# A change to a kernel

A Trainium2 kernel in raw Bass. Each change is traced through the code before it is run; then its result is given, and at the end why.

## The inputs

From the reference program:

~~~python
kernel_name = 'mk_gnn_resnorm_d4_gnn_r32_5e09a2'
~~~

The reference program's inputs, by name, type and shape:

~~~text
x: float32 [3125, 128]
src: int32 [50000]
dst: int32 [50000]
edge_attr_128: float32 [50000, 128]
L0_gnn_u: float32 [1, 64]
L0_gnn_W1a: float32 [256, 256]
L0_gnn_b1a: float32 [256]
L0_gnn_W1b: float32 [256, 256]
L0_gnn_b1b: float32 [256]
L0_gnn_W2a: float32 [384, 256]
L0_gnn_b2a: float32 [256]
L0_gnn_W2b: float32 [256, 128]
L0_gnn_b2b: float32 [128]
L1_gnn_W1: float32 [128, 128]
L1_gnn_att_src1: float32 [4, 32]
L1_gnn_att_dst1: float32 [4, 32]
L1_gnn_b1: float32 [128]
L1_gnn_W2: float32 [128, 128]
L1_gnn_att_src2: float32 [1, 128]
L1_gnn_att_dst2: float32 [1, 128]
L1_gnn_b2: float32 [128]
L2_gnn_Ws0: float32 [128, 256]
L2_gnn_Wn0: float32 [128, 256]
L2_gnn_b0: float32 [256]
L2_gnn_Ws1: float32 [256, 256]
L2_gnn_Wn1: float32 [256, 256]
L2_gnn_b1: float32 [256]
L2_gnn_Ws2: float32 [256, 128]
L2_gnn_Wn2: float32 [256, 128]
L2_gnn_b2: float32 [128]
L3_gnn_mlp_w: float32 [128, 128]
L3_gnn_mlp_b: float32 [128]
L3_gnn_scale: float32 [128]
~~~

## The kernel

This version passes the check below. Parts that the changes do not touch are left out, as marked.

~~~python
from contextlib import ExitStack
import concourse.bass as bass
from concourse import mybir
F32 = mybir.dt.float32
BF16 = mybir.dt.bfloat16
I32 = mybir.dt.int32
ALU = mybir.AluOpType
ACT = mybir.ActivationFunctionType
AX_X = mybir.AxisListType.X
P = 128
N_NODES, N_EDGES, D = 3125, 50000, 128
NB = -(-N_EDGES // P)
NT = 26
NODES = NT * P
S = NB + NT - 1
G = 4
PAIRS = 4
UNROLL = 4
NG = S // G
CH = 98
NCH = 4
BCH = S // 4
# ... lines 23 to 32 stand in the diff
           "mlpT": (1, 128), "b2a": (1, 2), "sb0": (1, 2), "sb1": (1, 2)}
BIAS_ROWS = {"sb2": 128, "mlp_b": 128}
SPREAD_ROWS = {"b1a": 256, "b2b": 128, "gb1": 128, "gb2": 128, "scale": 128}
def offsets(sizes):
    at, out = 0, {}
# ... lines 38 to 44 left out
PASSES = ["mlp", "gat1", "gat2", "sage0", "sage1", "sage2", "pool"]
ROW = {"mlp": 256, "gat1": D + HEADS, "gat2": D + 1, "sage0": 128, "sage1": 256, "sage2": 128, "pool": 128}
# ... lines 47 to 54 stand in the diff
RING = 4
TABLE_PARTS = 4
NPACK = -(-NT // 4)
TERMS = (384, 448)
def fills_read(upto, who):
# ... lines 60 to 66 stand in the diff
        def sem(name):
            return ctx.enter_context(nc.semaphore(name))
        table = {k: nc.dram_tensor(f"table_{k}", (NODES, ROW[k]), F32, kind="Internal").ap() for k in PASSES}
# ... lines 70 to 80 stand in the diff
        r_sb = sb("r_sb", [P, R_COLS])
        ident = sb("ident", [P, P])
        ones = sb("ones", [P, P])
        iota_i = sb("iota_i", [P, S], I32)
        iota = sb("iota", [P, S])
        part_i = sb("part_i", [P, 1], I32)
        part = sb("part", [P, 1])
        src_idx = sb("src_idx", [P, S + 2 * G], I32)
        dst_rel = sb("dst_rel", [P, S])
# ... lines 90 to 95 stand in the diff
        gcat = {"gat1": sb("gcat1", [P, D + 2 * HEADS]), "gat2": sb("gcat2", [P, D + 2])}
        att_block = sb("att_block", [P, 2 * HEADS])
        head_mask = sb("head_mask", [P, HEADS])
        small = sb("small", [P, 8, NT * HEADS])
        stat = sb("stat", [P, 3, NT])
        inv_row = sb("inv_row", [P, NT])
        leaks = sb("leaks", [P, 2, 3, G * HEADS])
        idx_stage = sb("idx_stage", [P, PAIRS, 2 * G], I32)
        rows = sb("rows", [P, 2, G, 256])
        onehot = sb("onehot", [P, 2, G, P])
        ea_sb = sb("ea_sb", [P, 2, G, P])
        s_run = sb("s_run", [P, 2, G * P])
        w_run = sb("w_run", [P, 2, G * P])
        flat = big[:, :, :].rearrange("p a n -> p (a n)")
        def part_of_big(at, n):
            return flat[:, at:at + n]
        lo = 3 * NODES
# ... lines 113 to 138 left out
        row_b = part_of_big(8640, 4 * 2 * P // 2).bitcast(BF16).rearrange("p (q k e) -> p q k e", q=4, k=2)
        sum_T = big[:, 0:3, :]
        def sum_rows(k):
# ... lines 142 to 147 stand in the diff
        hp = y_flat[:, 2048:3072].rearrange("p (b n) -> p b n", b=2)
        hidden = h_sb[:, :, :].rearrange("p t f -> p (t f)")[:, 0:8 * COLS].rearrange("p (k u n) -> p k u n", k=2, u=4)
        flags = y_sb[0:1, :, :].rearrange("p t f -> p (t f)")
# ... lines 151 to 154 left out
        def weight(name, c, m0=0, m=None):
            n = WEIGHTS[name][1]
            at = W_AT[name] + c * n + m0
            return w_sb[:, at:at + (n - m0 if m is None else m)]
# ... lines 159 to 182 left out
        fill_done, read_by = sem("fill_done"), {"act": sem("read_by_act"), "dve": sem("read_by_dve")}
        table_written = sem("table_written")
        acc_zeroed = sem("acc_zeroed")
# ... lines 186 to 196 left out
        sums_scaled = sem("sums_scaled")
        edges_weighed, loops_weighed, loops_added, attended = (
            sem("edges_weighed"), sem("loops_weighed"), sem("loops_added"), sem("attended"))
# ... lines 200 to 209 stand in the diff
        edge_product, pre_ready, parts_ready, elu_ready = (
            sem("edge_product"), sem("pre_ready"), sem("parts_ready"), sem("elu_ready"))
# ... lines 212 to 220 left out
        def has(g, back=0):
            return not isinstance(g, int) or 0 <= g - back < NG
        def early(x, n):
            return isinstance(x, int) and x < n
        def slots(eng, slot, tail, head=2, tiles_of=None, ways=2):
            head = -(-head // UNROLL) * UNROLL
            def tiles(g, groups):
                if not tiles_of or not has(g, tiles_of[1]):
                    return [()] * groups
                values = step_values(tiles_of[0], tile_i, g - tiles_of[1], NT - 1, groups)
                return [(values[u * G:(u + 1) * G],) for u in range(groups)]
            for g in range(head):
                slot(g, g % ways, *tiles(g, 1)[0])
            with eng.Fori(head // UNROLL, NG // UNROLL) as i:
                values = tiles(i * UNROLL, UNROLL)
                for u in range(UNROLL):
                    slot(i * UNROLL + u, u % ways, *values[u])
            for g in range(NG, NG + tail):
                slot(g, g % ways, *tiles(g, 1)[0])
        def half(g, b):
            return g // 2 if isinstance(g, int) else (g - b) // 2
        def step_values(eng_type, ints, g, top, groups=1):
            return nc.values_load_multi_w_load_instructions(
# ... lines 244 to 256 stand in the diff
            sp.dma_start(edges_in[0:CH, :], edges_i).then_inc(edges_loaded, 16)
            sp.dma_start(xT[:, :], xT_in).then_inc(x_loaded, 16)
            def write_parts(to, rows_sb, per, ready):
                units = packs(per)
                for i in range(TABLE_PARTS):
                    lo, hi = (-(-len(units) * k // TABLE_PARTS) for k in (i, i + 1))
                    tiles = slice(units[lo][0], units[hi - 1][-1] + 1)
                    sp.wait_ge(*ready(hi - 1))
                    sp.dma_start(to[:, tiles, :], rows_sb[:, tiles, :]).then_inc(table_written, 16)
# ... lines 266 to 292 left out
                def slot(s, b):
                    if has(s, 1):
                        if not early(s, 3):
                            sp.wait_ge(rise_ready, n * NG + s - 2)
                        load_rows_of(neg_rows, neg_b, neg_loaded, s - 1, 1 - b)
                    if has(s):
                        if not heads:
                            load_ea(s, b, taken, n * NG)
                        else:
                            if not early(s, 2):
                                sp.wait_ge(rel_ready, n * NG + s - 1)
                            load_rows_of(rel_rows, rel_b, rel_loaded, s, b)
# ... lines 305 to 316 left out
            for u, tiles in enumerate(packs(4)):
                sp.wait_ge(x_ready, 3 * NPACK + u + 1)
# ... lines 319 to 323 left out
        @block.gpsimd
        def _(pool):
            pool.iota(iota_i[:, :], pattern=[[1, S]], base=0, channel_multiplier=0).then_inc(iotas_ready, 1)
# ... lines 327 to 335 stand in the diff
                def pair(p, par, peeled):
                    for b in range(2):
                        if not (peeled and p * 2 < n):
# ... lines 339 to 345 stand in the diff
                        for j in range(G):
                            pool.indirect_dma_start(
                                to[(2 * par + b) % n][:, j, 0:ROW[k]], None, table[k],
# ... lines 349 to 368 stand in the diff
            pe.wait_ge(below_ready, 1)
            for c in range(NCH):
                mm = pe.matmul(ps[0:NT - 1, 0, 0:1], below[0:CH, c, 0:NT - 1], ones[0:CH, 0:1],
# ... lines 372 to 376 left out
            def fill(name, u):
                n = FIRST_FILL[name] + u
                if n >= RING:
                    who = FILLS[n - RING][2]
                    pe.wait_ge(read_by[who], fills_read(n - RING + 1, who))
                return ps[:, n % RING, :]
            def row_products(name, per, width, terms, bias, wait_for=None):
                for u, tiles in enumerate(packs(per)):
                    bank = fill(name, u)
                    if wait_for:
                        wait_for(tiles)
                    for i, t in enumerate(tiles):
                        to = bank[:, i * width:(i + 1) * width]
                        for n, (act, w) in enumerate(terms):
                            mm = pe.matmul(to, act[:, pick(t)], w, start=(n == 0),
                                           stop=(n == len(terms) - 1 and bias is None))
                        if bias is not None:
                            mm = pe.matmul(to, ones[0:1, :], bias, start=False, stop=True)
                    mm.then_inc(fill_done, 1)
            def column_products(name, terms_of):
                for c in range(NCOL):
                    at = slice(c * COLS, (c + 1) * COLS)
                    for m in range(2):
                        bank = fill(name, 2 * c + m)
                        terms = terms_of(m)
                        for n, (w, act) in enumerate(terms):
                            mm = pe.matmul(bank[:, 0:COLS], w, act[:, at], start=(n == 0), stop=(n == len(terms) - 1))
                        mm.then_inc(fill_done, 1)
            def turn_rows(name, of, ready, before=0):
                for u, tiles in enumerate(packs(4)):
                    bank = fill(name, u)
                    pe.wait_ge(ready, before + u + 1)
                    for i, t in enumerate(tiles):
                        mm = pe.transpose(bank[:, i * P:(i + 1) * P], of(t), ident[:, :])
                    mm.then_inc(fill_done, 1)
# ... lines 412 to 472 left out
            for m in range(2):
                for u, tiles in enumerate(packs(4)):
                    bank = fill("mT", 7 * m + u)
# ... lines 476 to 478 left out
            for u, tiles in enumerate(packs(4)):
                bank = fill("flag", u)
                for i, t in enumerate(tiles):
                    mm = pe.transpose(bank[0:1, i * P:(i + 1) * P], mean[:, t, 2 * P:2 * P + 1], ident[:, :])
                mm.then_inc(fill_done, 1)
            pe.wait_ge(read_by["act"], fills_read(FIRST_FILL["hid0"], "act"))
# ... lines 485 to 488 left out
            def wait_for_hidden(tiles):
                pe.wait_ge(hid0_ready, 2 * -(-(tiles[-1] + 1) * P // COLS))
            row_products("out0", 4, D, [(big[:, 0, :], weight("W2b", 0)), (big[:, 1, :], weight("W2b", 1))], None,
                         wait_for_hidden)
# ... lines 493 to 504 stand in the diff
                width = SUMS[k]
                if heads:
                    pe.wait_ge(adst_ready, n + 1)
                def take(x, b):
                    pe.wait_ge(gathered[b], 16 * G * (loads_before(k) + half(x, b) + 1))
                    if not heads:
                        pe.wait_ge(ea_loaded[b], 16 * G * (NG // 2 + half(x, b) + 1))
                    if not early(x, 2):
                        pe.wait_ge(hp_ready, at + x - 1)
                    for j in range(G):
                        if heads:
                            mm = pe.transpose(ps[:, 2 + b, j * P:(j + 1) * P], rows[:, b, j, 0:D], ident[:, :])
                        else:
                            to = ps[:, b, j * P:(j + 1) * P]
# ... lines 519 to 575 left out
                def finish(x, b):
                    pe.wait_ge(turned_ready, at + x + 1)
# ... lines 578 to 584 stand in the diff
                def slot(s, b, tiles=None):
                    turn_both(s, b)
                    if has(s, 1):
                        take(s - 1, 1 - b)
                    if has(s, 1) and heads:
                        spread_logits(s - 1, 1 - b)
                    if has(s) and heads:
                        add_terms(s, b, tiles)
                    if has(s, 4):
                        finish(s - 4, b)
                slots(pe, slot, 4, head=6, tiles_of=(mybir.EngineType.PE, 0) if heads else None)
            pe.wait_ge(read_by["act"], fills_read(FIRST_FILL["gT"], "act"))
            softmax_pass("gat1")
            turn_rows("gT", lambda t: y_sb[:, t, :], g1_ready)
            pe.wait_ge(read_by["act"], fills_read(FIRST_FILL["h2"], "act"))
            row_products("h2", 3, D + 2, [(big[:, 3, :], gcat["gat2"][:, :])], None)
# ... lines 601 to 645 stand in the diff
            softmax_pass("pool")
            for u, tiles in enumerate(packs(4)):
                bank = fill("last", 2 * u)
# ... lines 649 to 651 left out
                mm.then_inc(fill_done, 1)
                bank = fill("last", 2 * u + 1)
                pe.wait_ge(read_by["act"], fills_read(FIRST_FILL["last"] + 2 * u + 1, "act"))
                for i, t in enumerate(tiles):
                    to = bank[:, i * D:(i + 1) * D]
                    pe.matmul(to, xT[:, pick(t)], weight("mlpT", 0), start=True, stop=False)
                    mm = pe.matmul(to, ones[0:1, :], bias_row("mlp_b"), start=False, stop=True)
                mm.then_inc(fill_done, 1)
        @block.scalar
        def _(act):
            links = [0]
            def link(ins):
                links[0] += 1
                ins.then_inc(act_link, 1)
                act.wait_ge(act_link, links[0])
# ... lines 667 to 672 stand in the diff
                n = FIRST_FILL[name] + u
                act.wait_ge(fill_done, n + 1)
                return ps[:, n % RING, :]
            def copy_rows(name, per, width, to, func=ACT.Copy):
                for u, tiles in enumerate(packs(per)):
                    bank = filled(name, u)[:, 0:len(tiles) * width].rearrange("p (t f) -> p t f", f=width)
                    act.activation(to[:, tiles[0]:tiles[-1] + 1, 0:width], bank, func).then_inc(read_by["act"], 1)
            def copy_turned(name, to):
                for u, tiles in enumerate(packs(4)):
                    bank = filled(name, u)
                    act.activation(to[:, tiles[0] * P:(tiles[-1] + 1) * P], bank[:, 0:len(tiles) * P], ACT.Copy)\
                       .then_inc(read_by["act"], 1)
# ... lines 685 to 729 left out
            for c in range(NCOL):
                for m in range(2):
                    u = 2 * c + m
                    bank = filled("hid0", u)
# ... lines 734 to 737 left out
                    act.activation(pos_node(u % 4), bank[:, 0:COLS], ACT.Relu, bias=weight("b2a", 0)[:, m:m + 1])\
                       .then_inc(read_by["act"], 1)
                    low_exp(u)
            def norm(n):
                for u in range(NPACK):
                    act.wait_ge(centered, (n - 1) * NPACK + u + 1)
                    at = pack_columns(u)
                    act.activation(spare[:, at], y_flat[:, at], ACT.Square).then_inc(squared, 1)
                act.wait_ge(var_ready, n)
                act.activation(stat[:, 1, :], stat[:, 2, :], ACT.Sqrt).then_inc(rooted, 1)
# ... lines 748 to 754 stand in the diff
                extra = 2 * heads if heads else D
                def make_logits(x, b):
# ... lines 757 to 763 left out
                def copy_turned_sums(x, b):
                    act.wait_ge(turn_done, at + x + 1)
                    if not early(x, 2):
                        act.wait_ge(summed, base[k] + x - 1)
# ... lines 768 to 780 left out
                def slot(s, b):
                    if has(s, 3):
                        square_distances(k, s - 3, 1 - b, last_rel)
                    if has(s, 4):
                        copy_turned_sums(s - 4, b)
                    if has(s, 1) and heads:
                        make_logits(s - 1, 1 - b)
                    if has(s, 3):
                        mark_edges(n, s - 3, 1 - b)
                    if has(s, 2):
                        exponentials(s - 2, b)
# ... lines 792 to 797 left out
            for step in range(NPACK + 1):
                if step < NPACK:
                    at = pack_columns(step)
                    act.wait_ge(attended, step + 1)
                    act.activation(spare[:, at], y_flat[:, at], ACT.Relu, scale=-1.0).then_inc(negative_ready, 1)
# ... lines 803 to 811 left out
            def relu_columns(name, bias, to):
                for c in range(NCOL):
                    for m in range(2):
# ... lines 815 to 821 stand in the diff
            norm(3)
            softmax_pass("pool")
            for u, tiles in enumerate(packs(4)):
                at = pack_columns(u)
                act.activation(xT[:, at], filled("last", 2 * u)[:, 0:len(tiles) * P], ACT.Copy).then_inc(read_by["act"], 1)
                act.activation(y_flat[:, at], filled("last", 2 * u + 1)[:, 0:len(tiles) * D], ACT.Relu)\
                   .then_inc(read_by["act"], 1)
            norm(4)
        @block.vector
        def _(dve):
            links = [0]
            def link(ins):
# ... lines 834 to 839 stand in the diff
            link(dve.tensor_copy(part[:, :], part_i[:, :]))
            link(dve.tensor_scalar(ident[:, :], iota[:, 0:P], part[:, 0:1], None, ALU.is_equal))
# ... lines 842 to 900 left out
            dve.tensor_copy(bc[:, :], filled("Wc", 2)[0:1, 0:256]).then_inc(read_by["dve"], 1)
            dve.tensor_copy(gcat["gat1"][:, D:D + 2 * HEADS], filled("att", 0)[:, 0:2 * HEADS])\
               .then_inc(read_by["dve"], 1)
            dve.tensor_copy(gcat["gat2"][:, D:D + 2], filled("att", 1)[:, 0:2]).then_inc(read_by["dve"], 1)
            dve.tensor_copy(gcat["gat1"][:, 0:D], weight("gW1", 0))
            link(dve.tensor_copy(gcat["gat2"][:, 0:D], weight("gW2", 0)))
            def zero(k, what):
                dve.memset(what, 0.0).then_inc(acc_zeroed, 1)
                dve.wait_ge(acc_zeroed, PASSES.index(k) + 1)
            def make_onehot(k, g, b, values):
                dve.tensor_tensor(onehot[:, b], iota[:, 0:P].unsqueeze(1).to_broadcast([P, G, P]),
                                  values[:, bass.ds(g * G, G)].unsqueeze(2).to_broadcast([P, G, P]),
                                  ALU.is_equal).then_inc(onehot_ready, 1)
# ... lines 914 to 920 stand in the diff
                return add
            def accumulate(k, g, tiles, bank_of, acc):
                add = adding(k, g, tiles, bank_of, acc)
                for j in range(G):
                    add(j)
            dve.wait_ge(rows_stored, 128)
            mean = sum_rows("mlp")
            dve.wait_ge(table_written, 16 * TABLE_PARTS)
            link(dve.memset(pos_part[:, :, :, 256:257], 1.0))
            def mlp_slot(g, b, tiles=None):
                if isinstance(g, int) and g == 3:
                    dve.wait_ge(acc_zeroed, 1)
                if has(g, 3):
                    dve.wait_ge(summed, g - 2)
                    add = adding("mlp", g - 3, tiles, lambda j: ps[:, 4 + j, 0:SUMS["mlp"]].unsqueeze(1),
                                 lambda t: mean[:, bass.ds(t, 1), :])
# ... lines 937 to 962 left out
            link(dve.tensor_tensor(mean, mean, inv_row[:, :].unsqueeze(2).to_broadcast([P, NT, SUMS["mlp"]]),
                                   ALU.mult))
# ... lines 965 to 979 left out
            def per_node(a):
                return a.unsqueeze(2).to_broadcast([P, a.shape[1], D])
            def of_pack(u):
                return slice(packs(4)[u][0], packs(4)[u][-1] + 1)
            def bank_rows(name, u):
                return filled(name, u)[:, 0:len(packs(4)[u]) * D].rearrange("p (t f) -> p t f", f=D)
# ... lines 986 to 1017 left out
                dve.tensor_tensor(y_sb[:, of_pack(u), :], bank_rows("out0", u), x_sb[:, of_pack(u), :], ALU.add)\
# ... lines 1019 to 1034 left out
            def softmax_pass(k):
# ... lines 1036 to 1106 left out
                def slot(s, b, tiles=None):
# ... lines 1108 to 1133 left out
                    if has(s, 3):
                        run_weights(s - 3, 1 - b)
                    add(3)
# ... lines 1137 to 1143 stand in the diff
                m = NT * heads
                def sm(i):
                    return small[:, i, 0:m].rearrange("p (t h) -> p t h", t=NT)
                total, top = acc[:, :, D:D + heads], acc[:, :, D + heads:D + 2 * heads]
# ... lines 1148 to 1164 left out
                first = n * NPACK
                def over(a, u):
# ... lines 1167 to 1175 left out
                def add_loop(u):
                    dve.wait_ge(edges_weighed, first + u + 1)
                    dve.wait_ge(loops_weighed, first + u + 1)
                    dve.tensor_tensor(y_sb[:, of_pack(u), :], y_sb[:, of_pack(u), :], loop[:, of_pack(u), :], ALU.add)\
                       .then_inc(loops_added, 1)
                def add_bias(u):
                    dve.wait_ge(loops_added, first + u + 1)
                    row = spread(bias).unsqueeze(1).to_broadcast([P, len(packs(4)[u]), D])
# ... lines 1184 to 1190 stand in the diff
                dve.tensor_scalar(y_sb[:, of_pack(u), :], y_sb[:, of_pack(u), :], 0.0, None, ALU.max)\
                   .then_inc(positive_ready, 1)
            def join_elu(u):
                dve.wait_ge(positive_ready, u + 1)
                dve.scalar_tensor_tensor(y_sb[:, of_pack(u), :],
                                         spare.rearrange("p (t f) -> p t f", t=NT)[:, of_pack(u), :], -1.0,
                                         y_sb[:, of_pack(u), :], ALU.add, ALU.add).then_inc(g1_ready, 1)
            in_packs(*attention_output("gat1", softmax_pass("gat1"), "gb1"), pause, pause, positive_side, join_elu)
            dve.wait_ge(read_by["act"], fills_read(FIRST_FILL["x2T"], "act"))
            split_terms("gat2")
            def join_attention(u):
                dve.wait_ge(attended, NPACK + u + 1)
# ... lines 1203 to 1253 stand in the diff
            def bound_totals(u):
                dve.tensor_scalar(totals(u), totals(u), 1.0, None, ALU.max).then_inc(totals_bounded, 1)
# ... lines 1256 to 1262 left out
            def scale_output(u):
                dve.wait_ge(read_by["act"], fills_read(FIRST_FILL["last"] + 2 * u + 2, "act"))
                row = spread("scale").unsqueeze(1).to_broadcast([P, len(packs(4)[u]), D])
                dve.tensor_tensor(y_sb[:, of_pack(u), :], y_sb[:, of_pack(u), :], row, ALU.mult).then_inc(y_half, 1)
            def add_both_residuals(u):
                dve.wait_ge(y_half, u + 1)
                dve.scalar_tensor_tensor(y_sb[:, of_pack(u), :], x_sb[:, of_pack(u), :], 2.0, y_sb[:, of_pack(u), :],
                                         ALU.mult, ALU.add).then_inc(y_made, 1)
            dve.wait_ge(table_written, 16 * 7 * TABLE_PARTS)
            norm(4, bound_totals, invert_totals, divide, pause, scale_output, add_both_residuals)
def lay_out(inputs):
    import numpy as np
    a = {k: np.asarray(v) for k, v in inputs.items()}
# ... lines 1276 to 1281 stand in the diff
    dst[-1] = -1
    tables = [src, dst[1:-1], dst[:-2], dst[2:]]
    edges_i = np.ascontiguousarray(np.stack(tables).reshape(4, NCH, CH, P).transpose(2, 0, 1, 3)).reshape(CH, -1)
    ea = np.zeros((NB * P, D), np.float32)
    ea[:N_EDGES] = a["edge_attr_128"]
    ea_blocks = np.ascontiguousarray(ea.reshape(NB, P, D).transpose(0, 2, 1))
    x_rows = np.zeros((NODES, D), np.float32)
# ... lines 1289 to 1301 left out
 "Ws0": a["L2_gnn_Ws0"], "Wn0": a["L2_gnn_Wn0"],
# ... lines 1303 to 1306 left out
    for name, (c, m) in WEIGHTS.items():
        cols.append(weights[name].reshape(c, P, m).transpose(1, 0, 2).reshape(P, c * m))
    bias = {"sb2": a["L2_gnn_b2"],
# ... lines 1310 to 1316 stand in the diff
    }
def kernel(**inputs):
# ... lines 1319 to 1330 left out
~~~

## The check

Each version is built for the chip and then run in the instruction-level simulator with its race detector on. The run must end, and the outputs must be finite and agree with the reference within bounds. A version can fail by a data race, a semaphore race, a deadlock, NaN or inf, wrong values, a read of memory that it has not written, or a refusal by the build. The simulator fills memory that was never written with NaN and refuses most reads of bytes that still belong to an earlier tile.

## Change 1, to the kernel above

~~~diff
--- before.py
+++ after.py
@@ -23,10 +23,15 @@
 COLS = 416
 NCOL = NODES // COLS
 PAD_NODE = NODES - 1
+RING_BLOCKS = 52
+RING_GROUPS = RING_BLOCKS // G
+NBG = -(-NB // G)
+LAG = -(-(G - 1 + NT) // G)
 NEG = -1.0e30
 EPS = 1e-5
 HEADS = 4
 assert NG % (2 * PAIRS) == 0 and NG % UNROLL == 0 and UNROLL % 2 == 0 and S % (2 * G) == 0 and NCH * CH >= NB and NCOL * COLS == NODES and S <= 512 and NT * P > N_NODES + 1
+assert RING_BLOCKS % G == 0 and RING_GROUPS > LAG + 1 and NB <= 8 * RING_BLOCKS
 WEIGHTS = {"W1a": (2, 256), "W1bT": (2, 256), "W2a": (3, 256), "W2b": (2, 128), "gW1": (1, 128), "gW2": (1, 128),
            "gW1T": (1, 128), "gW2T": (1, 128), "att1": (1, 2), "att2": (1, 2), "b1b": (1, 2),
            "Ws0": (1, 256), "Wn0": (1, 256), "Ws1": (2, 256), "Wn1": (2, 256), "Ws2": (2, 128), "Wn2": (2, 128),
@@ -47,8 +52,8 @@
 SUMS = {"mlp": 2 * P + 1, "gat1": D + 2 * HEADS, "gat2": D + 2, "sage0": P, "sage1": 2 * P, "sage2": P, "pool": 2 * D}
 SOFTMAX = {"gat1": (0, HEADS), "gat2": (1, 1), "pool": (2, 0)}
 STAGES = [("tab0", 13, "dve"), ("Wc", 3, "dve"), ("att", 2, "dve"), ("mT", 14, "act"), ("flag", 7, "act"),
-          ("hid0", 16, "act"), ("out0", 7, "dve"), ("x1T", 7, "act"), ("h1", 9, "act"), ("invT", 7, "act"),
-          ("gT", 7, "act"), ("h2", 9, "act"), ("x2T", 7, "act"), ("sh0", 16, "act"), ("p1", 13, "act"),
+          ("hid0", 16, "act"), ("out0", 7, "dve"), ("x1T", 7, "act"), ("h1", 9, "act"),
+          ("gT", 7, "act"), ("h2", 9, "act"), ("x2T", 7, "act"), ("aT", 7, "act"), ("sh0", 16, "act"), ("p1", 13, "act"),
           ("sh1", 16, "act"), ("p2", 7, "act"), ("out2", 7, "dve"), ("last", 14, "act")]
 FILLS = [(name, u, who) for name, n, who in STAGES for u in range(n)]
 FIRST_FILL = {name: [f[0] for f in FILLS].index(name) for name, _, _ in STAGES}
@@ -60,7 +65,17 @@
     return sum(f[2] == who for f in FILLS[:upto])
 def packs(per):
     return [list(range(a, min(a + per, NT))) for a in range(0, NT, per)]
-def program(nc, edges_i, ea_blocks, x_rows, xT_in, wpack, bpack, rpack, out):
+SAGE = ["sage0", "sage1", "sage2"]
+SUMMED_ON_DVE = ["mlp", "gat1", "gat2", "sage1", "pool"]
+def ring_counts():
+    out, had = {}, [0] * RING_GROUPS
+    for k in SAGE:
+        for j in range(NBG):
+            had[j % RING_GROUPS] += 16 * min(G, NB - j * G)
+            out[k, j] = had[j % RING_GROUPS]
+    return out
+RING_COUNT = ring_counts()
+def program(nc, edges_i, src_blocks, ea_blocks, x_rows, xT_in, wpack, bpack, rpack, out):
     with ExitStack() as ctx:
         def sb(name, shape, dt=F32):
             return ctx.enter_context(nc.sbuf_tensor(name, shape, dt))
@@ -70,11 +85,10 @@
         neg_rows = nc.dram_tensor("neg_rows", (S, P), BF16, kind="Internal").ap()
         rel_rows = nc.dram_tensor("rel_rows", (S, P), BF16, kind="Internal").ap()
         ps = ctx.enter_context(nc.psum_tensor("ps", [P, 8, 512], F32))
-        big = sb("big", [P, 5, NODES])
+        big = sb("big", [P, 6, NODES])
         x_sb = sb("x_sb", [P, NT, D])
         xT = sb("xT", [P, NODES])
         h_sb = sb("h_sb", [P, NT, D + 2 * HEADS])
-        inv_T = sb("inv_T", [P, NODES])
         y_sb = sb("y_sb", [P, NT, D])
         w_sb = sb("w_sb", [P, W_COLS])
         b_sb = sb("b_sb", [1, B_COLS])
@@ -90,6 +104,9 @@
         last_rel = sb("last_rel", [P, S])
         tile_i = sb("tile_i", [1, S], I32)
         block_i = sb("block_i", [1, S], I32)
+        slot_i = sb("slot_i", [1, S], I32)
+        src_block = sb("src_block", [P, NB], I32)
+        zeros = sb("zeros", [1, 512])
         adst = sb("adst", [P, NT, 3 * HEADS], BF16)
         Wc = sb("Wc", [P, 2, 256])
         bc = sb("bc", [1, 256])
@@ -142,6 +159,9 @@
             at = lo if k == "sage2" else 0
             return part_of_big(at, NT * SUMS[k]).rearrange("p (t f) -> p t f", t=NT)
         spare = big[:, 2, :]
+        node_sums = ps[:, 0:7, :].rearrange("p a n -> p (a n)")[:, 0:NODES].rearrange("p (t f) -> p t f", t=NT)
+        slot_f = s_run[0:1, 0, 0:S]
+        over = s_run[0:1, 1, 0:S]
         big_rows = big[:, 3:5, :].rearrange("p a n -> p (a n)").rearrange("p (t f) -> p t f", t=NT)
         y_flat = y_sb[:, :, :].rearrange("p t f -> p (t f)")
         turned = y_flat[:, 0:2048].rearrange("p (b g f) -> p b g f", b=2, g=G)
@@ -200,10 +220,12 @@
         totals_bounded, totals_inverted = sem("totals_bounded"), sem("totals_inverted")
         negative_ready, positive_ready = sem("negative_ready"), sem("positive_ready")
         agg_scaled = sem("agg_scaled")
+        slots_ready, sums_read = sem("slots_ready"), sem("sums_read")
+        ring_filled = [sem(f"ring_filled{q}") for q in range(RING_GROUPS)]
+        src_loaded = sem("src_loaded")
         agg3_ready = sem("agg3_ready")
         out_written = sem("out_written")
         gathered = [sem("gathered0"), sem("gathered1")]
-        wide_gathered = [sem(f"wide_gathered{q}") for q in range(4)]
         idx_staged, pool_tick = sem("idx_staged"), sem("pool_tick")
         onehot_ready, summed, accumulated = sem("onehot_ready"), sem("summed"), sem("accumulated")
         ea_loaded = [sem("ea_loaded0"), sem("ea_loaded1")]
@@ -244,13 +266,13 @@
                 ints[0:1, bass.ds(g * G, groups * G)], engines=(eng_type,), min_val=0, max_val=top,
                 skip_runtime_bounds_check_because="the merge path, counted on the chip, stays in the grid")[1]
         base = {k: NG * n for n, k in enumerate(PASSES)}
-        def row_buffers(k):
-            if k == "sage1":
-                more = y_flat[:, 0:2 * G * 256].rearrange("p (b g f) -> p b g f", b=2, g=G)
-                return [rows[:, 0], rows[:, 1], more[:, 0], more[:, 1]], wide_gathered
-            return [rows[:, 0], rows[:, 1]], gathered
+        def ring_of(k):
+            at = {"sage0": 0, "sage1": 0, "sage2": 2 * NODES}[k]
+            return part_of_big(at, RING_BLOCKS * ROW[k]).rearrange("p (r f) -> p r f", f=ROW[k])
         def loads_before(k):
-            return sum(NG // 2 for p in PASSES[:PASSES.index(k)] if p != "sage1")
+            return sum(NG // 2 for p in PASSES[:PASSES.index(k)] if p not in SAGE)
+        def sums_before(k):
+            return G * NG * sum(p in SUMMED_ON_DVE for p in PASSES[:PASSES.index(k)])
         block = ctx.enter_context(nc.Block())
         @block.sync
         def _(sp):
@@ -327,9 +349,9 @@
             pool.iota(part_i[:, :], pattern=[[0, 1]], base=0, channel_multiplier=1).then_inc(iotas_ready, 1)
             pool.wait_ge(src_ready, 1)
             def gather_pass(k, *freed):
-                to, loaded = row_buffers(k)
+                to, loaded = [rows[:, 0], rows[:, 1]], gathered
                 n = len(to)
-                first = base[k] // 2
+                staged = loads_before(k) // (NG // 2) * (NG // 2 + 1)
                 def stage(pair, to):
                     pool.tensor_copy(idx_stage[:, to, :], src_idx[:, bass.ds(pair * 2 * G, 2 * G)])\
                         .then_inc(idx_staged, 1)
@@ -339,7 +361,7 @@
                             for read, read_at in freed:
                                 pool.wait_ge(read, read_at + p * 2 + b - (n - 1))
                         if b == 0:
-                            pool.wait_ge(idx_staged, PASSES.index(k) * (NG // 2 + 1) + p + 1)
+                            pool.wait_ge(idx_staged, staged + p + 1)
                             pool.sem_inc(pool_tick, 1)
                         else:
                             stage(p + 1, (par + 1) % PAIRS)
@@ -349,20 +371,32 @@
                                 bass.IndirectOffsetOnAxis(idx_stage[:, par, b * G + j:b * G + j + 1], 0))\
                                 .then_inc(loaded[(2 * par + b) % n], 16)
                 pool.wait_ge(table_written, 16 * TABLE_PARTS * (PASSES.index(k) + 1))
-                if first:
-                    pool.wait_ge(idx_staged, PASSES.index(k) * (NG // 2 + 1))
+                if staged:
+                    pool.wait_ge(idx_staged, staged)
                 stage(0, 0)
                 for p in range(PAIRS):
                     pair(p, p, True)
                 with pool.Fori(1, NG // (2 * PAIRS)) as i:
                     for p in range(PAIRS):
                         pair(i * PAIRS + p, p, False)
+            def gather_blocks(k):
+                ring = ring_of(k)
+                pool.wait_ge(table_written, 16 * TABLE_PARTS * (PASSES.index(k) + 1))
+                for j in range(NBG):
+                    if j >= RING_GROUPS:
+                        pool.wait_ge(summed, base[k] + j - RING_GROUPS + LAG)
+                    for block in range(j * G, min((j + 1) * G, NB)):
+                        pool.indirect_dma_start(
+                            ring[:, block % RING_BLOCKS, :], None, table[k],
+                            bass.IndirectOffsetOnAxis(src_block[:, block:block + 1], 0))\
+                            .then_inc(ring_filled[j % RING_GROUPS], 16)
+            pool.wait_ge(src_loaded, 16)
             gather_pass("mlp", (pre_ready, 0))
             gather_pass("gat1", (leak_ready, 0), (taken, 0))
             gather_pass("gat2", (leak_ready, NG), (taken, NG))
-            gather_pass("sage0", (summed, base["sage0"]))
-            gather_pass("sage1", (summed, base["sage1"]))
-            gather_pass("sage2", (summed, base["sage2"]))
+            gather_blocks("sage0")
+            gather_blocks("sage1")
+            gather_blocks("sage2")
             gather_pass("pool", (taken, 2 * NG))
         @block.tensor
         def _(pe):
@@ -493,12 +527,6 @@
             turn_rows("x1T", lambda t: x_sb[:, t, :], x_ready)
             pe.wait_ge(read_by["act"], fills_read(FIRST_FILL["h1"], "act"))
             row_products("h1", 3, D + 2 * HEADS, [(xT, gcat["gat1"][:, :])], None)
-            for u, tiles in enumerate(packs(4)):
-                bank = fill("invT", u)
-                for i, t in enumerate(tiles):
-                    mm = pe.matmul(bank[:, i * P:(i + 1) * P], inv_row[:, t:t + 1].to_broadcast([P, P]), ident[:, :],
-                                   start=True, stop=True)
-                mm.then_inc(fill_done, 1)
             def softmax_pass(k):
                 n, heads = SOFTMAX[k]
                 at, all_at = n * NG, base[k]
@@ -578,7 +606,7 @@
                     pe.wait_ge(onehot_ready, all_at + x + 1)
                     for j in range(G):
                         if not early(x, 1) and j % 2 == 0:
-                            pe.wait_ge(accumulated, G * (all_at + x - 1) + j + 2)
+                            pe.wait_ge(accumulated, sums_before(k) + G * (x - 1) + j + 2)
                         mm = pe.matmul(ps[:, 6 + j // 2, (j % 2) * 256:(j % 2) * 256 + width], onehot[:, b, j, :],
                                        turned[:, b, j, 0:width], start=True, stop=True)
                     mm.then_inc(summed, 1)
@@ -601,45 +629,66 @@
             pe.wait_ge(read_by["act"], fills_read(FIRST_FILL["x2T"], "act"))
             softmax_pass("gat2")
             turn_rows("x2T", lambda t: x_sb[:, t, :], x_ready, NPACK)
-            def sum_pass(k, by_row):
+            def clear_sums():
+                for bank in range(7):
+                    n = min(512, NODES - bank * 512)
+                    pe.matmul(ps[:, bank, 0:n], ones[0:1, :], zeros[0:1, 0:n], start=True, stop=False,
+                              skip_group_check=True)
+            def step_ints(ints, g, top):
+                return nc.values_load_multi_w_load_instructions(
+                    ints[0:1, g * G:(g + 1) * G], engines=(mybir.EngineType.PE,), min_val=0, max_val=top,
+                    skip_runtime_bounds_check_because="the merge path, counted on the chip, stays in the grid")[1]
+            def sum_pass(k):
                 all_at = base[k]
-                chunks = ROW[k] // P
-                buffers, loaded = row_buffers(k)
-                ways = len(buffers)
-                def slot(g, q):
-                    b = q % 2
-                    if ways == 2:
-                        pe.wait_ge(loaded[q], 16 * G * (loads_before(k) + half(g, q) + 1))
-                    else:
-                        pe.wait_ge(loaded[q], 16 * G * ((g - q) // 4 + 1))
+                ring = ring_of(k)
+                clear_sums()
+                for g in range(NG):
+                    b = g % 2
+                    tiles = step_ints(tile_i, g, NT - 1)
+                    slots_of = step_ints(slot_i, g, RING_BLOCKS - 1)
+                    blocks = min(g, NBG - 1)
+                    pe.wait_ge(ring_filled[blocks % RING_GROUPS], RING_COUNT[k, blocks])
                     pe.wait_ge(onehot_ready, all_at + g + 1)
-                    if not early(g, 2):
-                        pe.wait_ge(accumulated, G * (all_at + g - 1))
                     for j in range(G):
-                        to = ps[:, 4 + 2 * b + j // 2, (j % 2) * 256:(j % 2) * 256 + 256]
-                        if by_row:
-                            mm = pe.matmul(to[:, 0:P], onehot[:, b, j, :], buffers[q][:, j, 0:P], start=True, stop=True)
-                        else:
-                            for c in range(chunks):
-                                mm = pe.matmul(to[:, c * P:(c + 1) * P], buffers[q][:, j, c * P:(c + 1) * P],
-                                               onehot[:, b, j, :], start=True, stop=True)
+                        row = ring[:, bass.ds(slots_of[j], 1), :].rearrange("p o f -> p (o f)")
+                        to = node_sums[:, bass.ds(tiles[j], 1), :].rearrange("p o f -> p (o f)")
+                        mm = pe.matmul(to, onehot[:, b, j, :], row[:, 0:P], start=False, stop=False,
+                                       skip_group_check=True)
+                        if k == "sage1":
+                            if g:
+                                pe.wait_ge(accumulated, sums_before(k) + G * (g - 1) + j + 1)
+                            mm = pe.matmul(ps[:, 7, j * P:(j + 1) * P], onehot[:, b, j, :], row[:, P:2 * P],
+                                           start=True, stop=True)
                     mm.then_inc(summed, 1)
-                slots(pe, slot, 0, ways=ways)
-            sum_pass("sage0", False)
-            pe.wait_ge(agg_scaled, 1)
+            pe.wait_ge(slots_ready, 1)
+            pe.wait_ge(read_by["act"], fills_read(FIRST_FILL["aT"], "act"))
+            sum_pass("sage0")
+            pe.wait_ge(sums_read, NPACK)
+            turn_rows("aT", lambda t: y_sb[:, t, :], agg_scaled)
             pe.wait_ge(read_by["act"], fills_read(FIRST_FILL["sh0"], "act"))
             column_products("sh0", lambda m: [(weight("Ws0", 0, m * P, P), xT),
                                               (weight("Wn0", 0, m * P, P), sum_T[:, 0, :])])
             pe.wait_ge(read_by["act"], fills_read(FIRST_FILL["p1"], "act"))
-            row_products("p1", 2, 256, [(big[:, 3, :], weight("Wn1", 0)), (big[:, 4, :], weight("Wn1", 1))], None)
-            sum_pass("sage1", False)
-            pe.wait_ge(agg_scaled, 2)
-            column_products("sh1", lambda m: [(weight("Ws1", 0, m * P, P), big[:, 3, :]),
-                                              (weight("Ws1", 1, m * P, P), big[:, 4, :]),
-                                              (ident[:, :], sum_T[:, m, :])])
+            row_products("p1", 2, 256, [(big[:, 4, :], weight("Wn1", 0)), (big[:, 5, :], weight("Wn1", 1))], None)
+            pe.wait_ge(read_by["act"], fills_read(FIRST_FILL["sh1"], "act"))
+            sum_pass("sage1")
+            pe.wait_ge(agg_scaled, 2 * NPACK)
+            for c in range(NCOL):
+                at = slice(c * COLS, (c + 1) * COLS)
+                for m in range(2):
+                    bank = fill("sh1", 2 * c + m)
+                    pe.matmul(bank[:, 0:COLS], weight("Ws1", 0, m * P, P), big[:, 4, at], start=True, stop=False)
+                    for t in range(at.start // P, -(-at.stop // P)):
+                        lo, hi = max(at.start, t * P), min(at.stop, (t + 1) * P)
+                        pe.matmul(bank[:, lo - at.start:hi - at.start], (h_sb if m == 0 else y_sb)[:, t, 0:P],
+                                  ident[:, lo - t * P:hi - t * P], start=False, stop=False)
+                    pe.matmul(bank[:, 0:COLS], weight("Ws1", 1, m * P, P), big[:, 5, at], start=False, stop=True)\
+                      .then_inc(fill_done, 1)
             pe.wait_ge(read_by["act"], fills_read(FIRST_FILL["p2"], "act"))
             row_products("p2", 4, D, [(big[:, 0, :], weight("Wn2", 0)), (big[:, 1, :], weight("Wn2", 1))], None)
-            sum_pass("sage2", True)
+            pe.wait_ge(read_by["act"], fills_read(FIRST_FILL["out2"], "act"))
+            sum_pass("sage2")
+            pe.wait_ge(sums_read, 3 * NPACK)
             row_products("out2", 4, D, [(big[:, 0, :], weight("Ws2", 0)), (big[:, 1, :], weight("Ws2", 1))],
                          bias_row("sb2"))
             pe.wait_ge(read_by["dve"], fills_read(FIRST_FILL["last"], "dve"))
@@ -667,6 +716,7 @@
             act.dma_start(w_sb[:, :], wpack).then_inc(weights_loaded, 16)
             act.dma_start(b_sb[:, :], bpack).then_inc(weights_loaded, 16)
             act.dma_start(r_sb[:, :], rpack.rearrange("o n -> (o n)").partition_broadcast(P)).then_inc(weights_loaded, 16)
+            act.dma_start(src_block[:, :], src_blocks).then_inc(src_loaded, 16)
             act.dma_start(x_sb[:, :, :], x_rows.rearrange("(t p) f -> p t f", p=P)).then_inc(x_rows_loaded, 16)
             fills = [0]
             def filled(name, u):
@@ -748,7 +798,6 @@
             norm(1)
             copy_turned("x1T", xT)
             copy_rows("h1", 3, D + 2 * HEADS, h_sb)
-            copy_turned("invT", inv_T)
             def softmax_pass(k):
                 n, heads = SOFTMAX[k]
                 at = n * NG
@@ -815,7 +864,8 @@
                         bank = filled(name, 2 * c + m)
                         act.activation(big[:, to + m, c * COLS:(c + 1) * COLS], bank[:, 0:COLS], ACT.Relu,
                                        bias=weight(bias, 0)[:, m:m + 1]).then_inc(read_by["act"], 1)
-            relu_columns("sh0", "sb0", 3)
+            copy_turned("aT", big[:, 0, :])
+            relu_columns("sh0", "sb0", 4)
             copy_rows("p1", 2, 256, low)
             relu_columns("sh1", "sb1", 0)
             copy_rows("p2", 4, D, h_sb)
@@ -834,6 +884,7 @@
                 links[0] += 1
                 ins.then_inc(dve_link, 1)
                 dve.wait_ge(dve_link, links[0])
+            dve.memset(zeros[:, :], 0.0)
             link(dve.memset(ones[:, :], 1.0))
             dve.wait_ge(iotas_ready, 2)
             dve.tensor_copy(iota[:, :], iota_i[:, :])
@@ -914,7 +965,7 @@
             def adding(k, g, tiles, bank_of, acc):
                 def add(j):
                     to = acc(tiles[j])
-                    done = G * (base[k] + g) + j
+                    done = sums_before(k) + G * g + j
                     if not (isinstance(done, int) and done == 0):
                         dve.wait_ge(accumulated, done)
                     dve.tensor_tensor(to, to, bank_of(j), ALU.add).then_inc(accumulated, 1)
@@ -1137,7 +1188,7 @@
                     if has(s, 3):
                         run_products(s - 3, 1 - b)
                 slots(dve, slot, 5, head=6, tiles_of=(mybir.EngineType.DVE, 5))
-                dve.wait_ge(accumulated, G * (all_at + NG))
+                dve.wait_ge(accumulated, sums_before(k) + G * NG)
                 return acc
             def attention_output(k, acc, bias):
                 n, heads = SOFTMAX[k]
@@ -1184,7 +1235,7 @@
                     dve.tensor_tensor(y_sb[:, of_pack(u), :], y_sb[:, of_pack(u), :], row, ALU.add)\
                        .then_inc(attended, 1)
                 return weigh_edges, weigh_loop, add_loop, add_bias
-            dve.wait_ge(read_by["act"], fills_read(FIRST_FILL["invT"], "act"))
+            dve.wait_ge(read_by["act"], fills_read(FIRST_FILL["gT"], "act"))
             split_terms("gat1")
             def positive_side(u):
                 dve.wait_ge(g_low, u + 1)
@@ -1203,51 +1254,61 @@
                 dve.tensor_tensor(y_sb[:, of_pack(u), :], y_sb[:, of_pack(u), :], x_sb[:, of_pack(u), :], ALU.add)\
                    .then_inc(y_made, 1)
             norm(2, *attention_output("gat2", softmax_pass("gat2"), "gb2"), join_attention)
-            def sum_pass(k, by_row):
+            link(dve.tensor_copy(slot_f, block_i[:, :]))
+            for n in (4, 2, 1):
+                link(dve.tensor_scalar(over, slot_f, float(n * RING_BLOCKS), float(-n * RING_BLOCKS), ALU.is_ge, ALU.mult))
+                link(dve.tensor_tensor(slot_f, slot_f, over, ALU.add))
+            dve.tensor_copy(slot_i[:, :], slot_f).then_inc(slots_ready, 1)
+            def sum_pass(k):
                 all_at = base[k]
-                chunks = ROW[k] // P
-                rows_acc = sum_rows(k) if by_row else None
-                zero(k, rows_acc if by_row else big[:, 0:chunks, :])
-                def slot(g, b, tiles=None):
-                    if has(g):
-                        if not early(g, 2):
-                            dve.wait_ge(summed, all_at + g - 1)
-                        make_onehot(k, g, b, dst_rel)
-                    if has(g, 1):
-                        q = 1 - b
-                        dve.wait_ge(summed, all_at + g)
-                        if by_row:
-                            accumulate(k, g - 1, tiles, lambda j: ps[:, 4 + 2 * q + j // 2, (j % 2) * 256:(j % 2) * 256 + P]
-                                       .unsqueeze(1), lambda t: rows_acc[:, bass.ds(t, 1), :])
-                        else:
-                            accumulate(k, g - 1, tiles, lambda j: ps[:, 4 + 2 * q + j // 2,
-                                                              (j % 2) * 256:(j % 2) * 256 + chunks * P]
-                                       .rearrange("p (c n) -> p c n", c=chunks),
-                                       lambda t: big[:, 0:chunks, bass.ds(t * P, P)])
-                slots(dve, slot, 1, tiles_of=(mybir.EngineType.DVE, 1))
-                dve.wait_ge(accumulated, G * (all_at + NG))
-            sum_pass("sage0", False)
-            dve.tensor_tensor(big[:, 0, :], big[:, 0, :], inv_T[:, :], ALU.mult).then_inc(agg_scaled, 1)
-            dve.wait_ge(table_written, 16 * 5 * TABLE_PARTS)
-            sum_pass("sage1", False)
-            dve.tensor_tensor(big[:, 0, :], big[:, 0, :], inv_T[:, :], ALU.mult)
-            link(dve.tensor_tensor(big[:, 1, :], big[:, 1, :], inv_T[:, :], ALU.mult))
-            dve.sem_inc(agg_scaled, 1)
+                for g in range(NG):
+                    if g >= 2:
+                        dve.wait_ge(summed, all_at + g - 1)
+                    make_onehot(k, g, g % 2, dst_rel)
+                    if k == "sage1" and g:
+                        add_wide(g - 1)
+                if k == "sage1":
+                    add_wide(NG - 1)
+                    dve.wait_ge(accumulated, sums_before(k) + G * NG)
+                dve.wait_ge(summed, all_at + NG)
+            def add_wide(g):
+                tiles = step_values(mybir.EngineType.DVE, tile_i, g, NT - 1)
+                dve.wait_ge(summed, base["sage1"] + g + 1)
+                accumulate("sage1", g, tiles, lambda j: ps[:, 7, j * P:(j + 1) * P].unsqueeze(1),
+                           lambda t: y_sb[:, bass.ds(t, 1), :])
+            def scaled_sums(u, to):
+                return dve.tensor_tensor(to[:, of_pack(u), 0:D], node_sums[:, of_pack(u), :],
+                                         per_node(inv_row[:, of_pack(u)]), ALU.mult)
+            dve.sem_inc(acc_zeroed, 1)
+            sum_pass("sage0")
+            for u in range(NPACK):
+                scaled_sums(u, y_sb).then_inc(agg_scaled, 1)
+            dve.wait_ge(agg_scaled, NPACK)
+            dve.sem_inc(sums_read, NPACK)
+            dve.wait_ge(read_by["act"], fills_read(FIRST_FILL["sh0"], "act"))
+            zero("sage1", y_sb[:, :, :])
+            sum_pass("sage1")
+            for u in range(NPACK):
+                link(scaled_sums(u, h_sb))
+                dve.tensor_tensor(y_sb[:, of_pack(u), :], y_sb[:, of_pack(u), :], per_node(inv_row[:, of_pack(u)]),
+                                  ALU.mult).then_inc(agg_scaled, 1)
+            dve.wait_ge(agg_scaled, 2 * NPACK)
+            dve.sem_inc(sums_read, NPACK)
+            dve.sem_inc(acc_zeroed, 1)
             dve.wait_ge(read_by["act"], fills_read(FIRST_FILL["out2"], "act"))
-            sum_pass("sage2", True)
-            by_node = sum_rows("sage2")
-            def scale_sums(u):
-                dve.tensor_tensor(by_node[:, of_pack(u), :], by_node[:, of_pack(u), :],
-                                  per_node(inv_row[:, of_pack(u)]), ALU.mult).then_inc(sums_scaled, 1)
+            sum_pass("sage2")
+            for u in range(NPACK):
+                scaled_sums(u, y_sb).then_inc(sums_scaled, 1)
+            dve.wait_ge(sums_scaled, NPACK)
+            dve.sem_inc(sums_read, NPACK)
             def join_sage(u):
-                dve.wait_ge(sums_scaled, u + 1)
-                dve.tensor_tensor(y_sb[:, of_pack(u), :], bank_rows("out2", u), by_node[:, of_pack(u), :], ALU.add)\
+                dve.tensor_tensor(y_sb[:, of_pack(u), :], bank_rows("out2", u), y_sb[:, of_pack(u), :], ALU.add)\
                    .then_inc(read_by["dve"], 1)
             def add_residual(u):
                 dve.wait_ge(read_by["dve"], fills_read(FIRST_FILL["out2"] + u + 1, "dve"))
                 dve.scalar_tensor_tensor(y_sb[:, of_pack(u), :], y_sb[:, of_pack(u), :], 0.0, x_sb[:, of_pack(u), :],
                                          ALU.max, ALU.add).then_inc(y_made, 1)
-            norm(3, scale_sums, join_sage, add_residual)
+            norm(3, join_sage, add_residual)
             acc = softmax_pass("pool")
             def totals(u):
                 return acc[:, of_pack(u), D:2 * D]
@@ -1276,6 +1337,7 @@
     n = NCH * CH * P
     src = np.zeros(n, np.int32)
     src[:N_EDGES] = a["src"]
+    src_blocks = np.ascontiguousarray(src[:NB * P].reshape(NB, P).T)
     dst = np.full(n + 2, PAD_NODE, np.int32)
     dst[0] = -1
     dst[1:1 + N_EDGES] = a["dst"]
@@ -1310,7 +1372,7 @@
             "mlp_b": a["L3_gnn_mlp_b"]}
     spread = {"b1a": a["L0_gnn_b1a"], "b2b": a["L0_gnn_b2b"], "gb1": head_last(a["L1_gnn_b1"], 0), "gb2": a["L1_gnn_b2"], "scale": a["L3_gnn_scale"]}
     return {
-        "edges_i": edges_i, "ea_blocks": ea_blocks, "x_rows": x_rows, "xT_in": np.ascontiguousarray(x_rows.T),
+        "edges_i": edges_i, "src_blocks": src_blocks, "ea_blocks": ea_blocks, "x_rows": x_rows, "xT_in": np.ascontiguousarray(x_rows.T),
         "wpack": np.ascontiguousarray(np.concatenate(cols, axis=1)),
         "bpack": np.concatenate([bias[k].reshape(-1) for k in BIAS_ROWS]).reshape(1, -1),
         "rpack": np.concatenate([spread[k].reshape(-1) for k in SPREAD_ROWS]).reshape(1, -1),
~~~

### Trace

1. The hunks in order.
 - Constants: RING_BLOCKS 52, RING_GROUPS 13, NBG 98, LAG 8.
 - STAGES: invT leaves, aT enters before sh0.
 - Helpers: ring_counts, sums_before; program takes src_blocks.
 - SBUF: big has 6 planes, inv_T goes, slot_i, src_block and zeros come.
 - Views: node_sums on PSUM banks 0-6, slot_f and over in s_run.
 - Semaphores: slots_ready, sums_read, ring_filled[13], src_loaded; wide_gathered goes.
 - Pool queue: gather_blocks for the three sage passes; new staging count.
 - PE: invT products go; clear_sums and an unrolled sum_pass; sage1 also uses bank 7; aT turn; new sh1 products.
 - ACT: src_block load, aT copy, hidden planes 4 and 5.
 - DVE: zeros memset, slot_i arithmetic, one-hots, add_wide, scaled sums.
 - Host: src_blocks.

2. Space. Plane six adds 13312 B per partition and inv_T releases 13312 B. src_block adds 1564, slot_i 1664, zeros 2048, so growth is about 5.2 KiB. The total cannot be formed from the printed lines.

3. Is the ring ever overwritten early? S = 391+26-1 = 416 and NG = 104. Step s uses block s - tile, so a block of group q is last read at step 4q+3+25 = 4q+28, in PE group q+7. Refilling by group j = q+13 waits `base[k] + j - RING_GROUPS + LAG` = base+q+8, which is exactly that group complete. For j = 13 the wait is base+8; for j = 97, base+92. PE group g needs fill group g, whose release needs summed g-5, so no cycle forms.

4. Can `ring_filled` be met by the wrong increments? Group 0 waits 64 on semaphore 0; group 13 adds 64 only after PE passed that wait by eight groups. Group 97 has 391-388 = 3 blocks, 48 counts, and ring_counts uses `min(G, NB - j * G)`. The full sum is always awaited, as the Trainium skill's DMA page demands for a shared count. The next pass waits on table_written, hence on the previous sums.

5. Ring memory. sage0 takes 52*128 = 6656 columns, planes 0-1; sage1 takes 13312, planes 0-3; sage2 planes 2-3. Hidden sh0 lies in planes 4-5, sh1 in 0-1. The aT copy into plane 0 follows the last sage0 matmul through fill_done. The sage1 gathers wait for table sage1, which follows p1 and so sh0's reads of plane 0. sage2's gathers follow p2. The definition of `low` is left out; the removed wait for table 5 before zeroing planes 0-1 is replaced by the gather's own table wait.

6. slot_i. Block 390: 390-208 = 182, -104 = 78, -52 = 26, and 390 mod 52 = 26. Each op before the final copy into slot_i is linked. slot_f has 416 of 512 columns, and s_run is idle after norm(2). PE waits slots_ready before loading. src_block is loaded by ACT and awaited with `pool.wait_ge(src_loaded, 16)`.

7. PSUM accumulation. clear_sums runs start=True on banks 0-5 with 512 columns and bank 6 with 256, writing zeros and setting the bits on all 128 rows; later matmuls have start=False. By the Trainium skill's PSUM page those add where the bit is set. Tile t occupies columns 128t, so no tile straddles a bank. start=True in bank 7 clears only bank 7's bits. zeros is written at the start by DVE, long before. Values accumulate correctly: one-hot as stationary gives node rows.

8. Counts. sums_before("sage1") = 3*416 = 1248; DVE's `done` uses the same base; pool begins at 1664. acc_zeroed: mlp, gat1, gat2, sage0's sem_inc = 4, zero("sage1") waits 5. sums_read: 7, 14, 21, and out2 waits 21. agg_scaled: 7, then 14. staged for pool: 156//52*53 = 159. All agree.

9. Reads before reuse. aT writes banks 0-3 after `pe.wait_ge(sums_read, NPACK)`. y_sb is zeroed after the sh0 first-fill wait, so after aT was transposed and copied. sh1 waits agg_scaled 14, and scaled_sums into h_sb is linked before each increment. In sh1, column block 1 starts at 416: tile 3 gives ident columns 32-127 into bank columns 0-95, which fits. No order fault here.

10. Bank 7 in sage1. PE, for step g and each j:
`pe.wait_ge(accumulated, sums_before(k) + G * (g - 1) + j + 1)`, then a matmul into `ps[:, 7, j * P:(j + 1) * P]`. DVE in add_wide(g-1) reads `ps[:, 7, j * P:(j + 1) * P]` for j = 0..3, each add incrementing accumulated.
All four 128-column slices are 512 B each, so all four lie in the one 2 KiB bank 7.

11. First trips by hand. g = 0: PE writes four slices with no wait; summed reaches base+1. DVE makes one-hot 1, then add 0 of group 0 takes accumulated to 1249. PE at g = 1, j = 0 waits 1248+0+0+1 = 1249 and passes. DVE at the same moment passes `dve.wait_ge(accumulated, 1249)` for j = 1 and reads columns 128-255 of bank 7, while PE writes columns 0-127 of bank 7. Middle, g = 50, j = 1: PE waits 1248+196+2 = 1446, and DVE then reads slice 2. At g = 103 the pattern is the same.

12. Does anything order DVE's read of slice j+1 with PE's write of slice j? PE's next wait concerns only its own slice j+1. DVE's wait on summed is for the previous group. Nothing links them. The byte ranges are disjoint, yet the Trainium skill's PSUM page says a TensorE write and a VectorE access to one bank and quadrant collide even on disjoint columns, that the hardware does not arbitrate, and that guarding must be by bank. All four quadrants are used by both sides.

13. Does other printed code keep bank granularity? softmax `finish` waits only at even j for `... + j + 2`, which is both halves of bank 6 + j//2 read before either is rewritten. The removed sum_pass switched between banks 4-5 and 6-7 and waited for the whole earlier group. The new per-slice wait drops that protection.

14. Elsewhere during sums: banks 0-6 are written by PE, while DVE reads them only after `dve.wait_ge(summed, all_at + NG)`. ACT has no PSUM access then. sage0 and sage2 do not use bank 7.

15. Weighing. Ring reuse, counters and accumulation bits close. The one fault is bank 7 in sage1, where one increment of accumulated releases both a PE write and a DVE read of that bank, from g = 1 onward. It is a PSUM bank conflict reached on the first steps of sage1. The remaining doubts are whether timing lets the two miss each other, and the unformed space total. The forecast is a data race by bank conflict.

Verdict before the run: it fails with a data race (chance of passing: 27 in 100).

### Result

The version failed with a data race.

~~~text
PsumBankConflict: PSUM bank conflict (core 0): DVE READ(ps) and the earlier PE WRITE(ps) both use PSUM bank 7, partitions 0-31, and nothing orders them: the earlier instruction is PE instruction #7617 and engine DVE is only synchronized with PE instructions through #7615.
Prior Instruction I-16455 :  PE Matmult out=[dt.float32@ps_set+3584:[[4096, 128], [1, 128]]] in=[dt.float32@big_set:R[PE_tmp_16453][[19968, 128], [1, 128]], dt.float32@onehot_set+512:[[1024, 128], [1, 128]]] start_tensor_calc=True stop_tensor_calc=True tile_size=(128, 128) tile_position=(0, 0) 
Current Instruction I-41164 : DVE TensorTensor out=[dt.float32@y_sb_set:R[DVE_tmp_41169][[3328, 128], [1, 128]]] in=[dt.float32@y_sb_set:R[DVE_tmp_41169][[3328, 128], [1, 128]], dt.float32@ps_set+3712:[[4096, 128], [1, 128]]] op=AluOpType.add  update:S[accumulated]++1
~~~

## Trying a fix

Steps 10 to 12 found it. PE #7617, at `ps_set+3584`, is slice 0 of an odd step; DVE reads `ps_set+3712`, slice 1, synchronized only through #7615, the preceding group's end. PE must await all four adds before reusing bank 7; later waits are then redundant.

~~~diff
--- before.py
+++ after.py
@@ -656,6 +656,6 @@
                                        skip_group_check=True)
                         if k == "sage1":
-                            if g:
-                                pe.wait_ge(accumulated, sums_before(k) + G * (g - 1) + j + 1)
+                            if g and j == 0:
+                                pe.wait_ge(accumulated, sums_before(k) + G * g)
                             mm = pe.matmul(ps[:, 7, j * P:(j + 1) * P], onehot[:, b, j, :], row[:, P:2 * P],
                                            start=True, stop=True)
~~~

Before step g writes bank 7, all adds of group g-1 are complete; DVE's next reads wait for `summed` at the end of step g. Step 1 waits for 1252, step 103 for 1660. One-hot g is made before those adds, and they need only finished PE group g-1, so no cycle forms. No memory is added. The doubt is a later fault, chiefly the partial-column accumulation in sh1, sage2 or the handover to pool; their printed counts agree. Chance of passing: 80 in 100.

The patched version passed the check.

The run confirms that awaiting all four adds before the first write of bank 7 closes the conflict; it also bears out sh1, sage2 and the handover to pool under this check. The patched version was not run on a chip. This is a cure. It gives up overlap: the wait stands inside the loop, so node_sums products j = 1 to 3 also wait. A separate loop for the bank 7 products, with the wait before it, would spare them.

## Why change 1 failed

The page named in step 12 decides the case: a TensorE write and a VectorE access to one bank and quadrant need ordering even at disjoint columns. Before the change, the sum passes alternated between banks 4-5 and 6-7 and waited for all adds of the group that had last used the pair. A chip would be harmed whenever the two accesses overlap: the page reports an error and wrong reads for a TensorE write against a VectorE read.

The trace in hindsight. Steps 10 to 12 decided it. The numbers 1249, 1446, 1248, 1664 and 159 recount correctly. The build got as far as a run, so the space doubt of step 2 is settled. Step 15's doubt whether timing would let the two miss each other is settled too: the detector objects to missing order. The ring, count and reuse claims of steps 3 to 9 are supported by the patched version, which changes only the bank 7 wait. Step 5 left the definition of `low` open, and step 8's acc_zeroed count relies on left-out softmax lines for gat1 and gat2.

To carry over. When a change packs several slices into one PSUM bank that PE refills while DVE drains it, check that each PE write is ordered with every DVE access to that bank in the same 32-partition quadrant, not only with the accesses to the slice about to be rewritten.
